# A change to a kernel

A Trainium2 kernel in raw Bass. Each change is traced through the code before it is run; then its result is given, and at the end why.

## The inputs

The reference program's inputs, by name, type and shape:

~~~text
x: float32 [12500, 128]
src: int32 [200000]
dst: int32 [200000]
edge_attr_4: float32 [200000, 4]
edge_attr_64: float32 [200000, 64]
edge_weight: float32 [200000]
node_vec1: float32 [12500, 1]
L0_gnn_W_self: float32 [128, 128]
L0_gnn_b_self: float32 [128]
L0_gnn_W_neigh: float32 [128, 128]
L0_gnn_b_neigh: float32 [128]
L0_gnn_scale: float32 [256]
L0_gnn_offset: float32 [256]
L1_gnn_W_sc0: float32 [32, 32]
L1_gnn_W_sc1: float32 [32, 32]
L1_gnn_W_l1_0: float32 [32, 32]
L1_gnn_W_l1_1: float32 [32, 32]
L1_gnn_W_fc1: float32 [64, 64]
L1_gnn_W_fc2: float32 [64, 128]
L1_gnn_W_l2_A0: float32 [32, 32]
L1_gnn_W_l2_B0: float32 [32, 32]
L1_gnn_W_l2_C1: float32 [32, 32]
L1_gnn_W_l2_D1: float32 [32, 32]
L1_gnn_W_l3_A: float32 [32, 1]
L1_gnn_W_l3_B: float32 [32, 1]
~~~

## The kernel

This version passes the check below. Parts that the changes do not touch are left out, as marked.

~~~python
import concourse.bass as bass
from concourse import mybir
from contextlib import ExitStack
F32 = mybir.dt.float32
I32 = mybir.dt.int32
ALU = mybir.AluOpType
ACT = mybir.ActivationFunctionType
AX = mybir.AxisListType
P = 128
N = 12500
E = 200000
D = 128
MUL = 32
EF = 64
TH = 4
HE = P * TH
TS = 2 * TH
SG = 2 * HE
NSG = -(-E // SG)
NFULL = E // SG
LAST = E - SG
TWICE = NFULL * SG - LAST
NH = 2 * NSG
IDLE = TWICE // HE * TH
W = 40
NT = max(N + W + 4, -(-N // 512) * 512)
FAR = 1.0e6
NP = P
CB = 4
BN = NP * CB
NB = -(-N // BN)
NPADB = NB * BN
PLAST = (N - (NB - 1) * BN) // CB
# ... lines 34 to 46 stand in the diff
HLAST = (N - (NHB - 1) * HB) // HC
def sweep(eng, body, first, last, lo, hi, ring=UN):
    for s in range(first, lo):
        body(s, s // ring, s % ring)
    with eng.Fori(lo // ring, hi // ring) as q:
        for j in range(ring):
            body(q * ring + j, q, j)
    for s in range(hi, last):
        body(s, s // ring, s % ring)
def at(s, q, j, back, ring=UN):
    return s - back, q + (j - back) // ring, (j - back) % ring
def settle(eng, mark):
    eng.sem_inc(mark, 1)
def done(eng, signal, step, back=0):
    if not isinstance(step, int) or step >= back:
        eng.wait_ge(signal, step - back + 1)
def uses(eng, signal, rnd, each):
    if not isinstance(rnd, int) or rnd > 0:
        eng.wait_ge(signal, rnd * each)
def refine(dve, v, r0, t, r, steps, m):
    dve.scalar_tensor_tensor(out=t[:, 0, :], in0=r0, scalar=-0.5, in1=v, op0=ALU.mult, op1=ALU.mult).then_inc(steps, 1)
    dve.wait_ge(steps, m * 3 + 1)
    dve.tensor_tensor(t[:, 1, :], t[:, 0, :], r0, ALU.mult).then_inc(steps, 1)
    dve.wait_ge(steps, m * 3 + 2)
    dve.scalar_tensor_tensor(out=r, in0=t[:, 1, :], scalar=1.5, in1=r0, op0=ALU.add, op1=ALU.mult).then_inc(steps, 1)
    dve.wait_ge(steps, m * 3 + 3)
def graph_layers(nc, a, out):
    with ExitStack() as ctx:
        def sb(name, shape, dt=F32):
            return ctx.enter_context(nc.sbuf_tensor(name, shape, dt))
        def sem(name):
            return ctx.enter_context(nc.semaphore(name))
        def bank(name, shape, scope):
            return scope.enter_context(nc.psum_tensor(name, shape, F32))
        base_d = nc.dram_tensor("base_scratch", (N, D), F32, kind="Internal").ap()
        f_d = nc.dram_tensor("f_scratch", (NPADB, D), F32, kind="Internal").ap()
        xs_d = nc.dram_tensor("xs_scratch", (NPADB, 2 * D), F32, kind="Internal").ap()
        passed, cleared, z_st = sem("passed"), sem("cleared"), [sem(f"sums_zeroed{i}") for i in range(NTAB)]
        sums_d = [nc.dram_tensor(f"sums_scratch{i}", (NPAD, D), F32, kind="Internal").ap() for i in range(NTAB)]
        ang_d = nc.dram_tensor("angle_scratch", (1, NPADB), F32, kind="Internal").ap()
        hid_d = nc.dram_tensor("hid_scratch", (NSG * P, TS // 2 * P), F32, kind="Internal").ap()
        dstf = sb("dstf", [P, NH, TH])
# ... lines 89 to 95 stand in the diff
        iota_f = sb("iota_f", [P, P])
        ident = sb("ident", [P, P])
        ones = sb("ones", [P, P])
        self_wT = sb("self_wT", [P, D])
        neigh_wT = sb("neigh_wT", [P, D])
        node_w = sb("node_w", [P, 2 * D])
        fc1_w = sb("fc1_w", [P, 2 * EF])
        fc2_w = sb("fc2_w", [P, 2 * D])
        lin_w = sb("lin_w", [P, 5, D])
        bias4 = sb("bias4", [1, 2, CB, D])
        vecs = sb("vecs", [P, 4, D])
        attr = sb("attr", [NP, NB * CB])
        attr_s = sb("attr_s", [NP, NB * CB])
        attr_h = sb("attr_h", [NP, NHB * HC])
        ZPART = NPAD * D // P // ZSPLIT
        assert ZPART * ZSPLIT * P == NPAD * D
# ... lines 112 to 121 left out
        srow_p = early.enter_context(nc.sbuf_tensor("srow_first", [P, NPRE, SG], I32))
# ... lines 123 to 125 left out
        with ExitStack() as s0:
            def tmp(name, shape, dt=F32):
                return s0.enter_context(nc.sbuf_tensor(name, shape, dt))
# ... lines 129 to 133 left out
            part_f = tmp("part_f", [P, 1])
            w_nat = tmp("w_nat", [P, 2, D])
            rows = tmp("rows", [1, 4, D])
# ... lines 137 to 163 left out
            with nc.Block() as block:
                @block.sync
                def _(sp):
# ... lines 167 to 171 left out
                    for g in range(NPRE):
# ... lines 173 to 175 left out
                        sp.dma_start(srow_p[:, g, :],
                                     a["src"][of_g].rearrange("(o e) -> o e", o=1).to_broadcast([P, SG])).then_inc(first_ld[g], 16)
# ... lines 178 to 183 left out
                    sp.dma_start(rows[:, 0:2, :], a["L0_gnn_scale"].rearrange("(o b d) -> o b d", o=1, b=2)).then_inc(wts_in, 16)
                    sp.dma_start(rows[:, 2:4, :], a["L0_gnn_offset"].rearrange("(o b d) -> o b d", o=1, b=2)).then_inc(wts_in, 16)
# ... lines 186 to 191 left out
                    sp.dma_start(attr_r[0:NB - 1, :, :].rearrange("b p c -> b (p c)"),
                                 a["node_vec1"][0:(NB - 1) * BN].rearrange("(b n) o -> b (n o)", b=NB - 1)).then_inc(wts_in, 16)
                    sp.dma_start(attr_r[NB - 1:NB, 0:PLAST, :].rearrange("b p c -> b (p c)"),
                                 a["node_vec1"][(NB - 1) * BN:N].rearrange("(b n) o -> b (n o)", b=1)).then_inc(wts_in, 16)
                    sp.dma_start(attr_rh[0:NHB - 1, :, :].rearrange("b p c -> b (p c)"),
                                 a["node_vec1"][0:(NHB - 1) * HB].rearrange("(b n) o -> b (n o)", b=NHB - 1)).then_inc(wts_in, 16)
                    sp.dma_start(attr_rh[NHB - 1:NHB, 0:HLAST, :].rearrange("b p c -> b (p c)"),
                                 a["node_vec1"][(NHB - 1) * HB:N].rearrange("(b n) o -> b (n o)", b=1)).then_inc(wts_in, 16)
                @block.scalar
                def _(act):
# ... lines 202 to 204 left out
                    for i in range(NTAB):
                        for z in range(ZSPLIT):
                            act.dma_start(sums_d[i].rearrange("(p r) d -> p (r d)", p=P)[:, z * ZPART:(z + 1) * ZPART],
                                          zeros[:, :]).then_inc(z_st[i], 16)
                @block.gpsimd
                def _(pool):
# ... lines 211 to 217 left out
                    pool.memset(ident[:, :], 0.0).then_inc(idn, 1)
# ... lines 219 to 222 left out
                    pool.affine_select(out=ident[:, :], in_=ident[:, :], compare_op=ALU.not_equal, fill=1.0,
                                       base=0, pattern=[[-1, P]], channel_multiplier=1).then_inc(idf, 1)
                @block.vector
                def _(dve):
                    step = 0
                    def link(ins):
                        nonlocal step
                        step += 1
                        ins.then_inc(step0, 1)
                        dve.wait_ge(step0, step)
# ... lines 233 to 238 stand in the diff
                    dve.tensor_copy(dst_r[:, 3, :], dst_i[:, 3, :]).then_inc(rows_f, 1)
                    dve.wait_ge(rows_f, 2)
                    dve.tensor_reduce(ext[:, 0, :], dst_r[:, :, :], AX.X, ALU.min)
                    dve.tensor_reduce(ext[:, 1, 0:3], dst_r[:, 0:3, :], AX.X, ALU.max)
                    link(dve.scalar_tensor_tensor(out=own[:, :], in0=dst_r[:, 3, :], scalar=FAR, in1=dst_r[:, 3, :],
                                                  op0=ALU.is_lt, op1=ALU.mult))
                    link(dve.tensor_reduce(ext[:, 1, 3:4], own[:, :], AX.X, ALU.max))
                    link(dve.tensor_tensor(span[:, :], ext[:, 1, :], ext[:, 0, :], ALU.subtract))
                    dve.wait_ge(idf, 1)
                    dve.tensor_tensor(diag[:, :, :], ident[0:98, None, 0:98].to_broadcast([98, 4, 98]),
                                      ext[:, 0, :, None].to_broadcast([98, 4, 98]), ALU.mult).then_inc(diag_d, 1)
                    dve.tensor_reduce(span1[:, :], span[:, :], AX.X, ALU.max).then_inc(span_d, 1)
# ... lines 251 to 257 stand in the diff
                    link(dve.tensor_scalar(tot[:, 1:2], tot[:, 0:1], 1.0 / W, 0.5 + 0.25 / W, ALU.mult, ALU.add))
                    link(dve.tensor_scalar(tot[:, 2:3], tot[:, 1:2], ROUND, ROUND, ALU.add, ALU.subtract))
                    dve.tensor_copy(npass_i[:, :], tot[:, 2:3])
                    dve.wait_ge(rows_t, 1)
                    for k in range(TH):
# ... lines 263 to 266 left out
                    link(dve.tensor_scalar(base0[:, :], ps_b[:, :], float(N), None, ALU.min))
                    dve.tensor_copy(base[:, :], base0[:, :])
                    dve.tensor_copy(base_i[:, :], base0[0:1, :])
                    dve.tensor_scalar(more[:, 0:1], tot[:, 2:3], 1.5, None, ALU.is_gt)
                    link(dve.tensor_scalar(floor[:, :], iota_f[0:1, 0:NHB - 1], float(HB), None, ALU.mult))
                    dve.tensor_tensor(under[:, 4:NH - 4].rearrange("o (h c) -> o h c", c=2 * UN),
                                      base0[0:1, 4:NH - 4].rearrange("o (h c) -> o h c", c=2 * UN),
                                      floor[:, :, None].to_broadcast([1, NHB - 1, 2 * UN]), ALU.is_lt)
                    link(dve.tensor_scalar(under[:, NH - 4:NH], base0[0:1, NH - 4:NH], float((NHB - 1) * HB), None, ALU.is_lt))
# ... lines 276 to 293 left out
                def _(pe):
# ... lines 295 to 304 left out
                    pe.transpose(ps_s[:, :], span1[:, :], ident[0:98, 0:98]).then_inc(span_t, 1)
# ... lines 306 to 312 left out
                    pe.matmul(ps_v[:, :, :], ones[0:1, :], rows[:, :, :], start=True, stop=True).then_inc(wT_d, 1)
        def rows_of(t, b):
            n = used(b) * CB if t.shape[0] < NPADB else BN
            return t[bass.ds(b * BN, n), :].rearrange("(p c) d -> p (c d)", c=CB)
        def used(b):
            return PLAST if isinstance(b, int) and b == NB - 1 else NP
        def flat(tile):
            return tile.rearrange("p c d -> p (c d)")
        def live(b):
            return not isinstance(b, int) or 0 <= b < NB
# ... lines 323 to 328 left out
        def live_sg(s):
            return not isinstance(s, int) or 0 <= s < NSG
        def live_self(b):
            return not isinstance(b, int) or 0 <= b < NHB
        assert NHB * UN == NSG
        with ExitStack() as s2:
            def tmp(name, shape, dt=F32):
                return s2.enter_context(nc.sbuf_tensor(name, shape, dt))
            def sem(name):
                return s2.enter_context(nc.semaphore(name))
            src_s = tmp("src_s", [P, UN, TS], I32)
            srow_s = tmp("srow_s", [P, UN, SG], I32)
            ew_s = tmp("ew_s", [P, UN, TS])
            xw_s = tmp("xw_s", [W, UN, 2, D])
# ... lines 343 to 351 stand in the diff
            vals = tmp("vals", [P, UN, TS, D])
            past = tmp("past", [P, NH, TH])
            e64_s = tmp("e64_s", [P, UN, TS, EF])
            eT = tmp("eT", [P, 2, TS // 2, P])
# ... lines 356 to 371 left out
            ps_n = [bank(f"ps_n{i}", [W, TH, P], s2) for i in range(2)]
            ps_v = [bank(f"ps_v{i}", [P, TH, D], s2) for i in range(2)]
            ps_t = bank("ps_et", [P, TS // 2, P], s2)
            ps_h = [bank(f"ps_eh{i}", [P, TS // 2, P], s2) for i in range(2)]
# ... lines 376 to 382 stand in the diff
            hid_st = [sem(f"n_hid_st{i}") for i in range(UN)]
            e_tr, e_eT, e_fc1, e_sig, e_hid = sem("e_tr"), sem("e_eT"), sem("e_fc1"), sem("e_sig"), sem("e_hid")
            x_ld, res_st = sem("self_x_ld"), sem("self_res_st")
            w_in, w_scaled = sem("late_w_in"), sem("late_w_scaled")
            s_keep = sem("self_keep")
            s_tr, s_xT, s_mm, s_relu = sem("self_tr"), sem("self_xT"), sem("self_mm"), sem("self_relu")
# ... lines 389 to 402 stand in the diff
                    @block.sync
                    def _(sp):
                        def loads(s, q, j):
                            b0 = sp.value_load(near_i[0:1, bass.ds(s * 2, 1)], min_val=0, max_val=N - W)
                            b1 = sp.value_load(near_i[0:1, bass.ds(s * 2 + 1, 1)], min_val=0, max_val=N - W)
                            e0 = first_edge(sp, s)
                            done(sp, n_to, s, UN)
                            settle(sp, passed)
                            done(sp, n_psv, s, UN)
                            settle(sp, passed)
                            if not is_first(s):
                                sp.dma_start(src_s[:, j, :].rearrange("p (h k) -> p h k", h=2),
                                             edges_of(a["src"], e0, False)).then_inc(ld[j], 16)
                                sp.dma_start(srow_s[:, j, :],
                                             a["src"][bass.ds(e0, SG)].rearrange("(o e) -> o e", o=1).to_broadcast([P, SG])).then_inc(ld[j], 16)
                                sp.dma_start(ew_s[:, j, :].rearrange("p (h k) -> p h k", h=2),
                                             edges_of(a["edge_weight"], e0, False)).then_inc(ld[j], 16)
                            sp.dma_start(xw_s[:, j, 0, :], a["x"][bass.ds(b0, W), :]).then_inc(xw_ld[j], 16)
                            sp.dma_start(xw_s[:, j, 1, :], a["x"][bass.ds(b1, W), :]).then_inc(xw_ld[j], 16)
                            done(sp, e_tr, s, UN)
                            if not is_first(s):
                                sp.dma_start(e64_s[:, j, :, :].rearrange("p (h k) e -> p h (k e)", h=2),
                                             edges_of(a["edge_attr_64"], e0, True)).then_inc(e64_ld[j], 16)
# ... lines 426 to 429 left out
                        def late_weights():
                            n = 0
                            def put(to, fro):
                                nonlocal n
                                sp.dma_start(to, fro).then_inc(w_in, 16)
# ... lines 435 to 450 left out
                        def body(s, q, j):
                            if isinstance(s, int) and s == NSG - UN:
                                late_weights()
                            if live_sg(s):
                                loads(s, q, j)
                                if j == 2:
                                    done(sp, s_xT, q, 1)
                                    done(sp, s_keep, q, 1)
                                    sp.dma_start(x_in[0:self_used(q), :, :].rearrange("p c d -> p (c d)"),
                                                 self_rows(a["x"], self_used(q), q)).then_inc(x_ld, 16)
                            if j == 3 and live_self(q - 2):
                                done(sp, s_res, q - 2)
                                sp.dma_start(self_rows(base_d, self_used(q - 2), q - 2),
                                             res[0:self_used(q - 2), :, :].rearrange("p c d -> p (c d)")).then_inc(res_st, 16)
                            m, r, i = at(s, q, j, 3)
                            if live_sg(m):
                                done(sp, e_hid, m)
                                sp.dma_start(hid_d[bass.ds(m * P, P), :],
                                             hid[:, i, :, :].rearrange("p t e -> p (t e)")).then_inc(hid_st[i], 16)
                        sweep(sp, body, 0, NSG + 2 * UN, 8, 192)
                        for i in range(UN):
                            sp.wait_ge(hid_st[i], 16 * len(range(i, NSG, UN)))
                        sp.wait_ge(res_st, 16 * NHB)
                    @block.vector
                    def _(dve):
                        def self_statistics(b):
# ... lines 477 to 479 left out
                            last.then_inc(s_stat, 1)
                            dve.wait_ge(s_stat, b * 2 + 1)
# ... lines 482 to 484 left out
                            last.then_inc(s_stat, 1)
                            dve.wait_ge(s_stat, b * 2 + 2)
                            dve.tensor_scalar(var[:, :], mv[:, :, 1], 1e-9, None, ALU.add).then_inc(s_var, 1)
                        def self_result(b):
                            done(dve, s_sd, b)
                            dve.reciprocal(r0[:, :], sd[:, :]).then_inc(s_rs, 1)
# ... lines 491 to 495 left out
                            last.then_inc(s_cen, 1)
                            done(dve, s_cen, b)
                            dve.tensor_tensor(hn[:, :, :], hn[:, :, :], vecs[0:NP, 0, None, :].to_broadcast([NP, HC, D]),
                                              ALU.mult).then_inc(s_hn, 1)
                            done(dve, s_hn, b)
                            done(dve, s_keep, b)
                            dve.tensor_tensor(hn[:, :, :], hn[:, :, :], x_keep[:, :, :], ALU.add).then_inc(s_add, 1)
                            done(dve, s_add, b)
                            uses(dve, res_st, b, 16)
                            dve.tensor_tensor(res[:, :, :], hn[:, :, :], offs[:, None, :].to_broadcast([NP, HC, D]),
                                              ALU.add).then_inc(s_res, 1)
                        def late_weights():
                            dve.wait_ge(w_in, 16 * 24)
# ... lines 509 to 514 left out
                            dve.tensor_scalar(fc2_w[:, :], fc2_w[:, :], 1.0 / 8.0, None, ALU.mult).then_inc(w_scaled, 1)
                            dve.wait_ge(w_scaled, 1)
# ... lines 517 to 523 left out
                        def body(s, q, j):
# ... lines 525 to 532 left out
                        def edge_part(s, q, j):
                            k = j % 2
                            first = is_first(s)
                            rows = (srow_p if first else srow_s)[:, j, :].rearrange("p (h e k) -> p h k e", h=2, k=TH)
# ... lines 537 to 539 left out
                            else:
                                uses(dve, ld[j], loads_so_far(q, j), 48)
                            done(dve, n_to, s, 1)
                            dve.tensor_copy(srcf[:, :], (src_p if first else src_s)[:, j, :]).then_inc(n_srcf, 1)
                            done(dve, n_hot, s, 1)
                            dve.tensor_tensor(rel[:, :, :], dst0[:, bass.ds(s * 2, 2), :],
                                              near0[:, bass.ds(s * 2, 2), None].to_broadcast([P, 2, TH]),
# ... lines 547 to 555 stand in the diff
                                last = dve.tensor_scalar(hot[:, k, t, :], iota_f[:, 0:W],
# ... lines 557 to 575 stand in the diff
                            done(dve, e_sig, s)
                            uses(dve, hid_st[j], q, 16)
                            dve.scalar_tensor_tensor(out=hid[:, j, :, :], in0=sig[:, k, :, :], scalar=1.679,
                                                     in1=ps_h[k][:, :, :], op0=ALU.mult, op1=ALU.mult).then_inc(e_hid, 1)
                        sweep(dve, body, 0, NSG + 3, 4, 192)
                        dve.tensor_scalar(base[:, :], base[:, :], float(W), None, ALU.add).then_inc(n_bases, 1)
                        dve.wait_ge(n_bases, 1)
                        dve.tensor_tensor(past[:, :, :], dst0[:, :, :], base[:, :, None].to_broadcast([P, NH, TH]),
                                          ALU.is_lt).then_inc(n_bases, 1)
                        dve.tensor_scalar(near0[:, :], base[:, :], float(N - W), None, ALU.min).then_inc(n_bases, 1)
                        dve.wait_ge(n_bases, 3)
                        dve.scalar_tensor_tensor(out=dst0[:, :, :], in0=past[:, :, :], scalar=FAR, in1=dst0[:, :, :],
                                                 op0=ALU.mult, op1=ALU.add).then_inc(n_bases, 1)
# ... lines 589 to 591 left out
                    def _(pe):
                        def body(s, q, j):
                            m, r, i = at(s, q, j, 1)
                            if live_sg(m):
# ... lines 596 to 599 left out
                                for t in range(TS):
                                    last = pe.matmul(ps_v[t // TH][:, t % TH, :], near[:, k, t, :], xw_s[:, i, t // TH, :],
                                                     start=True, stop=True)
                                last.then_inc(n_psv, 1)
                            if live_sg(s):
# ... lines 605 to 608 left out
                                else:
                                    uses(pe, e64_ld[j], loads_so_far(q, j), 16)
                                done(pe, e_eT, s, 1)
                                for t in range(TS // 2):
                                    last = pe.transpose(ps_t[:, t, :], e64[:, j, 2 * t:2 * t + 2, :].rearrange("p t e -> p (t e)"),
                                                        ident[:, :])
                                last.then_inc(e_tr, 1)
# ... lines 616 to 624 stand in the diff
                                pe.matmul(ps_h[k][:, :, :], fc1_w[:, :], eT[:, k, :, :], start=True, stop=True).then_inc(e_fc1, 1)
                            if j == 3 and live_self(q):
                                uses(pe, x_ld, q + 1, 16)
                                done(pe, s_xT, q, 1)
                                for c in range(HC):
                                    last = pe.transpose(ps_self[:, 0, c, 0:NP], x_in[:, c, :], ident[0:NP, 0:NP])
                                last.then_inc(s_tr, 1)
                            if j == 0 and live_self(q - 1):
                                done(pe, s_xT, q - 1)
                                done(pe, s_relu, q - 1, 1)
                                pe.matmul(ps_self[0:NP, 1, :, :], ones[0:1, 0:NP], bias4[:, 0, 0:HC, :], start=True, stop=False,
                                          skip_group_check=True)
                                for c in range(HC):
                                    last = pe.matmul(ps_self[0:NP, 1, c, :], xT[:, c, :], self_wT[:, :], start=False,
                                                     stop=(c == HC - 1), skip_group_check=True)
                                last.then_inc(s_mm, 1)
                        sweep(pe, body, 0, NSG + 1, 4, 192)
                    @block.scalar
                    def _(act):
                        def body(s, q, j):
                            m, r, i = at(s, q, j, 1)
                            if live_sg(m):
# ... lines 647 to 650 left out
                                act.copy(vals[:, i, TH:TS, :], ps_v[1][:, :, :]).then_inc(n_vals, 1)
                            if live_sg(s):
# ... lines 653 to 655 left out
                                act.copy(eT[:, k, :, :], ps_t[:, :, :]).then_inc(e_eT, 1)
# ... lines 657 to 659 left out
                                act.copy(near[:, k, TH:TS, :], ps_n[1][:, :, :]).then_inc(n_near, 1)
                                done(act, e_fc1, s)
                                done(act, e_hid, s, 2)
                                act.activation(sig[:, k, :, :], ps_h[k][:, :, :], ACT.Sigmoid).then_inc(e_sig, 1)
                            if j == 3 and live_self(q):
                                uses(act, x_ld, q + 1, 16)
                                done(act, s_add, q, 1)
                                act.copy(x_keep[:, :, :], x_in[:, :, :]).then_inc(s_keep, 1)
                                done(act, s_tr, q)
                                done(act, s_mm, q, 1)
                                act.copy(xT[:, :, :], ps_self[:, 0, :, 0:NP]).then_inc(s_xT, 1)
                            if j == 0 and live_self(q - 1):
                                done(act, s_mm, q - 1)
                                done(act, s_cen, q - 1, 1)
                                act.activation(h[:, :, :], ps_self[0:NP, 1, :, :], ACT.Relu).then_inc(s_relu, 1)
                            if j == 1 and live_self(q - 1):
                                done(act, s_var, q - 1)
                                done(act, s_rs, q - 1, 1)
                                act.activation(sd[:, :], var[:, :], ACT.Sqrt).then_inc(s_sd, 1)
# ... lines 679 to 706 stand in the diff
                nc.all_engine_barrier(sems_to_clear=range(nums[0], nums[0] + len(nums)))
        early.close()
        g_stage, g_tr, g_lin, g_th, g_arg, g_trig = (sem("g_stage"), sem("g_tr"), sem("g_lin"), sem("g_th"), sem("g_arg"),
                                                     sem("g_trig"))
        g_xs, g_sin, g_t, g_y, g_st, g_var = sem("g_xs"), sem("g_sin"), sem("g_t"), sem("g_y"), sem("g_st"), sem("g_var")
# ... lines 712 to 721 left out
                                                  e_seg, e_sums, e_lin, e_add1, e_add, e_bases,
                                                  g_stage, g_tr, g_lin, g_th, g_arg, g_trig, g_xs, g_sin, g_t, g_y,
                                                  g_st, g_var, g_sd, g_rs, g_nw, g_nb, g_o, g_out]
        table = sb("table", [P, 2, NT])
        with ExitStack() as s3:
# ... lines 727 to 733 stand in the diff
            y = tmp("y_m", [NP, 2, CB, D])
            pack = tmp("pack", [NP, UN, CB, 2, D])
            f_sb = tmp("f_sb", [NP, UN, CB, D])
            x1T = tmp("x1T", [P, 2, CB, NP])
            st6 = tmp("st6_m", [NP, 2, CB, 6])
# ... lines 739 to 743 left out
            rs = tmp("rs_m", [NP, 2, CB])
            ps_m = [bank(f"ps_mm{i}", [NP, CB, D], s3) for i in range(2)]
            ps_n = bank("ps_mn", [P, CB, P], s3)
            ps_t = bank("ps_mt", [P, CB, P], s3)
            ps_f = [bank(f"ps_mf{i}", [NP, CB, 2 * D], s3) for i in range(2)]
# ... lines 749 to 755 stand in the diff
            m_var = [sem("m_var_h"), sem("m_var_y")]
            m_sd = [sem("m_sd_h"), sem("m_sd_y")]
            m_nw = [sem("m_nw_h"), sem("m_nw_y")]
            m_rs = [sem("m_rs_h"), sem("m_rs_y")]
            m_cen, m_hs, m_y, m_x1 = sem("m_cen"), sem("m_hs"), sem("m_y"), sem("m_x1")
            m_tr, m_x1T, m_f, m_pk = sem("m_tr"), sem("m_x1T"), sem("m_f"), sem("m_pk")
            def quad(r, i):
                return r * (TR // UN) + i // UN, i % UN
            with nc.Block() as block:
                @block.sync
                def _(sp):
# ... lines 767 to 794 stand in the diff
                            done(pool, m_x1, m, 2)
                            pool.tensor_tensor(y[:, i % 2, :, :], h[:, i % 2, :, :],
                                               vecs[0:NP, 1, None, :].to_broadcast([NP, CB, D]), ALU.mult).then_inc(m_hs, 1)
# ... lines 798 to 813 stand in the diff
                            k = i % 2
                            done(pe, m_nT, b)
                            done(pe, m_relu, b, 2)
                            pe.matmul(ps_m[k][:, :, :], ones[0:1, 0:NP], bias4[:, 1, :, :], start=True, stop=False,
                                      skip_group_check=True)
                            for c in range(CB):
                                last = pe.matmul(ps_m[k][:, c, :], nT[:, k, c, :], neigh_wT[:, :],
                                                 start=False, stop=(c == CB - 1), skip_group_check=True)
                            last.then_inc(m_mm, 1)
                        m, r, i = at(s, q, j, 5, TR)
                        if live(m):
                            done(pe, m_x1, m)
                            done(pe, m_x1T, m, 1)
                            for c in range(CB):
                                last = pe.transpose(ps_t[:, c, 0:NP], pack[:, i % UN, c, 0, :], ident[0:NP, 0:NP])
# ... lines 829 to 838 left out
                def _(act):
# ... lines 840 to 846 left out
                    def body(b, q, j):
                        if live(b):
                            act.copy(clear[:, bass.ds(b * (2 * NT // NB), 2 * NT // NB)], blank[:, :]).then_inc(cleared, 1)
                            done(act, m_sum, b)
                            done(act, m_mm, b, 2)
                            act.copy(nT[:, j % 2, :, :], ps_n[:, :, 0:NP]).then_inc(m_nT, 1)
# ... lines 853 to 865 left out
                        if live(m):
                            done(act, m_pk, m)
                            act.dma_start(rows_of(xs_d, m), pack[:, i, :, :, :].rearrange("p c g d -> p (c g d)")).then_inc(pk_st[i], 16)
                            act.dma_start(rows_of(f_d, m), flat(f_sb[:, i, :, :])).then_inc(pk_st[i], 16)
# ... lines 870 to 880 left out
                    for i in range(UN):
                        act.wait_ge(pk_st[i], 32 * len(range(i, NB, UN)))
                @block.vector
                def _(dve):
                    def statistics(m, rows, which, eps):
# ... lines 886 to 895 left out
                        dve.tensor_scalar(var[:, which, :], mv[:, which, :, 1], eps, None, ALU.add).then_inc(m_var[which], 1)
# ... lines 897 to 905 left out
                    def body(b, q, j):
# ... lines 907 to 921 left out
        with ExitStack() as s4:
            def tmp(name, shape, dt=F32):
                return s4.enter_context(nc.sbuf_tensor(name, shape, dt))
# ... lines 925 to 930 left out
            hot = tmp("hot1", [P, 2, TS, 4, W])
# ... lines 932 to 969 left out
            with nc.Block() as block:
                @block.vector
                def _(dve):
# ... lines 973 to 975 left out
                    dve.wait_ge(cleared, NB)
            npass = nc.values_load(nsum_i[0:1, 0:1], min_val=1, max_val=N // W + 2)
            with nc.Fori(0, npass):
                with nc.Block() as block:
                    @block.sync
                    def _(sp):
                        def body(s, q, j):
# ... lines 983 to 989 left out
                            sp.dma_start(hid[:, j, :, :].rearrange("p t e -> p (t e)"), hid_d[bass.ds(s * P, P), :]).then_inc(hid_ld[j], 16)
# ... lines 991 to 994 left out
                    def _(pool):
                        def body(s, q, j):
# ... lines 997 to 999 left out
                            for t in range(idle_tiles(s), TS):
                                pool.indirect_dma_start(
                                    out=fg[:, j, t, :], out_offset=None, in_=f_d,
                                    in_offset=bass.IndirectOffsetOnAxis(ap=src_s[:, j, t:t + 1], axis=0)).then_inc(gath[j], 16)
                        sweep(pool, body, 0, NSG, 4, 192)
                        for i in range(UN):
                            pool.wait_ge(gath[i], 16 * (TS * len(range(i, NSG, UN)) - (IDLE if i == (NSG - 1) % UN else 0)))
                        pool.dma_reset(range(min(x.num for x in gath), max(x.num for x in gath) + 1))
                    @block.tensor
                    def _(pe):
                        def body(s, q, j):
# ... lines 1011 to 1019 left out
                            if live_sg(m):
# ... lines 1021 to 1024 left out
                                for t in range(TS):
                                    hf = t // TH
# ... lines 1027 to 1053 left out
                    def _(act):
                        def body(s, q, j):
# ... lines 1056 to 1100 left out
                    def _(dve):
                        def from_sums(hb):
# ... lines 1103 to 1106 left out
                            dve.tensor_scalar(th[:, :], ps_ang[:, :], 0.1, None, ALU.mult).then_inc(g_lin, 1)
# ... lines 1108 to 1126 left out
                        def combined(hb):
                            done(dve, g_trig, hb)
                            dve.tensor_tensor(sin_a[:, :], trig[:, 0, :], attr_h[:, bass.ds(hb * HC, HC)], ALU.mult).then_inc(g_sin, 1)
                            dve.wait_ge(g_sin, hb * 2 + 1)
                            dve.tensor_scalar(sin_a[:, :], sin_a[:, :], 1.0 / 32.0, None, ALU.mult).then_inc(g_sin, 1)
# ... lines 1132 to 1157 left out
                            dve.tensor_scalar(var[:, :], mv[:, :, 1], 1e-5, None, ALU.add).then_inc(g_var, 1)
                        def normalised(hb):
# ... lines 1160 to 1163 left out
                            dve.scalar_tensor_tensor(out=nb[:, :], in0=mv[:, :, 0], scalar=-1.0,
                                                     in1=rs[:, :], op0=ALU.mult, op1=ALU.mult).then_inc(g_nb, 1)
                        def body(s, q, j):
                            if live_sg(s):
                                k = j % 2
                                done(dve, e_raw, s, 1)
                                dve.tensor_tensor(rel[:, :, :], dstf[:, bass.ds(s * 2, 2), :],
                                                  base[:, bass.ds(s * 2, 2), None].to_broadcast([P, 2, TH]),
                                                  ALU.subtract).then_inc(e_rel, 1)
                                done(dve, e_rel, s)
                                done(dve, e_hot, s, 2)
                                dve.tensor_tensor(raw[:, k, :, :], iota_f[:, None, 0:W].to_broadcast([P, TS, W]),
                                                  rel[:, :, :].rearrange("p h k -> p (h k)")[:, :, None].to_broadcast([P, TS, W]),
                                                  ALU.is_equal).then_inc(e_raw, 1)
                                done(dve, e_fc2, s)
                                if idle_tiles(s):
                                    dve.wait_ge(gath[j], 16 * (TS * (q + 1) - IDLE))
# ... lines 1181 to 1190 left out
                            if live_sg(m):
# ... lines 1192 to 1198 left out
                                dve.tensor_tensor(to, ps_c[i % 2][:, :, 0, :], to, ALU.add).then_inc(e_add1, 1)
                                done(dve, e_add1, m)
                                to = table[:, :, bass.ds(b1, W)]
                                dve.tensor_tensor(to, ps_c[i % 2][:, :, 1, :], to, ALU.add).then_inc(e_add, 1)
                            elif j == 3 and live_self(q - 2):
                                from_sums(q - 2)
                            if j == 0 and live_self(q - 2):
                                done(dve, e_add, m if live_sg(m) else NSG - 1)
                                done(dve, g_tr, q - 2, 1)
                                dve.tensor_copy(staged[:, :, :], table[:, :, bass.ds((q - 2) * HB, HB)]).then_inc(g_stage, 1)
# ... lines 1209 to 1215 left out
                        dve.tensor_scalar(base[:, :], base[:, :], float(W), None, ALU.add).then_inc(e_bases, 1)
                        dve.wait_ge(e_bases, 1)
                        dve.tensor_scalar(base_i[:, :], base[0:1, :], float(N), None, ALU.min).then_inc(e_bases, 1)
# ... lines 1219 to 1239 left out
~~~

## The check

Each version is built for the chip and then run in the instruction-level simulator with its race detector on. The run must end, and the outputs must be finite and agree with the reference within bounds. A version can fail by a data race, a semaphore race, a deadlock, NaN or inf, wrong values, a read of memory that it has not written, or a refusal by the build. The simulator fills memory that was never written with NaN and refuses most reads of bytes that still belong to an earlier tile.

## Change 1, to the kernel above

~~~diff
--- before.py
+++ after.py
@@ -34,13 +34,12 @@
 ROUND = 12582912.0
 PI = 3.14159250
 TWO_PI = (6.28125, 1.9340515136718750e-3, 1.2556635e-6)
-NTAB = 4
+NTAB = 2
 ZSPLIT = 3
 NPRE = 2
-HEAD = 3
 NPAD = 99 * P
 UN = 4
-TR = 8
+TR = 4
 HC = 2
 HB = NP * HC
 NHB = -(-N // HB)
@@ -89,7 +88,7 @@
         base0 = sb("base0", [P, NH])
         base = sb("base", [P, NH])
         base_i = sb("base_i", [1, NH], I32)
-        lower = sb("lower", [P, P])
+        upto = sb("upto", [P, TH, P])
         spare = sb("spare", [P, 1])
         npass_i = sb("npass_i", [1, 1], I32)
         nsum_i = sb("nsum_i", [1, 1], I32)
@@ -233,6 +232,7 @@
                     dve.memset(dst_i[:, 3, :], int(FAR)).then_inc(far_set, 1)
                     dve.memset(zeros[:, ZPART // 2:ZPART], 0.0).then_inc(z_set, 1)
                     dve.memset(lin_f[:, :, :], 0.0)
+                    dve.memset(upto[:, 0:TH - 1, :], 1.0)
                     dve.wait_ge(dst_in, 16)
                     dve.tensor_copy(dst_r[:, 0:3, :], dst_i[:, 0:3, :]).then_inc(rows_f, 1)
                     dve.wait_ge(dst2_in, 32)
@@ -251,7 +251,7 @@
                     dve.wait_ge(idn, 4)
                     dve.tensor_copy(iota_f[:, :], iota_i[:, :])
                     link(dve.tensor_copy(part_f[:, :], part_i[:, :]))
-                    dve.tensor_scalar(lower[:, :], iota_f[:, :], part_f[:, 0:1], None, ALU.is_lt)
+                    dve.tensor_scalar(upto[:, TH - 1, :], iota_f[:, :], part_f[:, 0:1], None, ALU.is_le)
                     dve.tensor_scalar(spare[:, :], part_f[:, :], float(N), None, ALU.add)
                     dve.wait_ge(span_t, 1)
                     link(dve.tensor_reduce(tot[:, 0:1], ps_s[:, :], AX.X, ALU.max))
@@ -343,9 +343,8 @@
             srcf = tmp("srcf", [P, TS])
             rel = tmp("rel0", [P, 2, TH])
             hot = tmp("hot0", [P, 2, TS, W])
-            same = tmp("same", [P, 2, TS, P])
-            junk = tmp("junk", [P, TS, P])
-            before = tmp("before", [P, TS])
+            same = [tmp(f"same{t}", [P, 2, 2, t + 1, P]) for t in range(TH)]
+            upon = tmp("upon", [P, TS])
             away = tmp("away", [P, 2, TS])
             to_i = tmp("to_i", [P, UN, TS], I32)
             near = tmp("near", [W, 2, TS, P])
@@ -376,7 +375,7 @@
             ld = [sem(f"n_ld{i}") for i in range(UN)]
             xw_ld = [sem(f"n_xw_ld{i}") for i in range(UN)]
             added = [sem(f"n_added{i}") for i in range(NTAB)]
-            n_srcf, n_rel, n_hot, n_same, n_before = sem("n_srcf"), sem("n_rel"), sem("n_hot"), sem("n_same"), sem("n_before")
+            n_srcf, n_rel, n_hot, n_same = sem("n_srcf"), sem("n_rel"), sem("n_hot"), sem("n_same")
             n_away, n_away2, n_to, n_psn, n_near = sem("n_away"), sem("n_away2"), sem("n_to"), sem("n_psn"), sem("n_near")
             n_psv, n_vals, n_scat, n_bases = sem("n_psv"), sem("n_vals"), sem("n_scat"), sem("n_bases")
             e64_ld = [sem(f"n_e64_ld{i}") for i in range(UN)]
@@ -389,14 +388,13 @@
             s_stat, s_var, s_cen, s_hn, s_add, s_sd = (sem("self_stat"), sem("self_var"), sem("self_cen"), sem("self_hn"),
                                                        sem("self_add"), sem("self_sd"))
             s_rs, s_nw, s_res = sem("self_rs"), sem("self_nw"), sem("self_res")
-            sems0 = [w_in, w_scaled, x_ld, res_st, s_tr, s_xT, s_mm, s_relu, s_stat, s_var, s_keep, s_cen, s_hn, s_add, s_sd, s_rs, s_nw, s_res] + ld + xw_ld + added + e64_ld + hid_st + [e_tr, e_eT, e_fc1, e_sig, e_hid] + [n_srcf, n_rel, n_hot, n_same, n_before, n_away, n_away2, n_to, n_psn, n_near,
+            sems0 = [w_in, w_scaled, x_ld, res_st, s_tr, s_xT, s_mm, s_relu, s_stat, s_var, s_keep, s_cen, s_hn, s_add, s_sd, s_rs, s_nw, s_res] + ld + xw_ld + added + e64_ld + hid_st + [e_tr, e_eT, e_fc1, e_sig, e_hid] + [n_srcf, n_rel, n_hot, n_same, n_away, n_away2, n_to, n_psn, n_near,
                                           n_psv, n_vals, n_scat, n_bases]
-            PER = TS // NTAB
             def is_first(s):
                 return isinstance(s, int) and s < NPRE
             def loads_so_far(q, j):
                 return q if j < NPRE else q + 1
-            assert IDLE % NTAB == 0 and IDLE % 2 == 0
+            assert IDLE == TH
             npass = nc.values_load(npass_i[0:1, 0:1], min_val=1, max_val=N // W + 1)
             with nc.Fori(0, npass):
                 with nc.Block() as block:
@@ -547,9 +545,14 @@
                                               ALU.subtract).then_inc(n_rel, 1)
                             done(dve, n_srcf, s)
                             done(dve, n_psn, s, 2)
+                            settle(dve, passed)
+                            done(dve, n_away2, s, 1)
                             for t in range(TS):
-                                last = dve.tensor_scalar(same[:, k, t, :], rows[:, t // TH, t % TH, :], srcf[:, t:t + 1], None,
-                                                         ALU.is_equal)
+                                hf, i = t // TH, t % TH
+                                last = dve.scalar_tensor_tensor(out=same[i][:, k, hf, :, :], in0=rows[:, hf, 0:i + 1, :],
+                                                                scalar=srcf[:, t:t + 1], in1=upto[:, TH - 1 - i:TH, :],
+                                                                op0=ALU.is_equal, op1=ALU.mult,
+                                                                accum_out=upon[:, t:t + 1])
                             last.then_inc(n_same, 1)
                             done(dve, n_rel, s)
                             for t in range(TS):
@@ -557,19 +560,11 @@
                                                          rel[:, t // TH, t % TH:t % TH + 1], weight[:, t:t + 1],
                                                          ALU.is_equal, ALU.mult)
                             last.then_inc(n_hot, 1)
-                            done(dve, n_before, s, 1)
-                            done(dve, n_away2, s, 1)
-                            for t in range(TS):
-                                last = dve.scalar_tensor_tensor(out=junk[:, t, :], in0=rows[:, t // TH, t % TH, :],
-                                                                scalar=srcf[:, t:t + 1], in1=lower[:, :],
-                                                                op0=ALU.is_equal, op1=ALU.mult,
-                                                                accum_out=before[:, t:t + 1])
-                            last.then_inc(n_before, 1)
                             dve.tensor_scalar(away[:, 0, :], srcf[:, :], -1.0, spare[:, 0:1], ALU.mult, ALU.add).then_inc(n_away, 1)
-                            done(dve, n_before, s)
+                            done(dve, n_same, s)
                             done(dve, n_away, s)
-                            dve.scalar_tensor_tensor(out=away[:, 1, :], in0=before[:, :], scalar=1.0, in1=away[:, 0, :],
-                                                     op0=ALU.min, op1=ALU.mult).then_inc(n_away2, 1)
+                            dve.scalar_tensor_tensor(out=away[:, 1, :], in0=upon[:, :], scalar=1.0, in1=away[:, 0, :],
+                                                     op0=ALU.is_gt, op1=ALU.mult).then_inc(n_away2, 1)
                             done(dve, n_away2, s)
                             done(dve, n_scat, s, 3)
                             dve.tensor_tensor(to_i[:, j, :], away[:, 1, :], srcf[:, :], ALU.add).then_inc(n_to, 1)
@@ -616,9 +611,11 @@
                                 done(pe, n_same, s)
                                 done(pe, n_hot, s)
                                 done(pe, n_near, s, 1)
-                                for t in range(TS):
-                                    last = pe.matmul(ps_n[t // TH][:, t % TH, :], hot[:, k, t, :], same[:, k, t, :],
-                                                     start=True, stop=True)
+                                for hf in range(2):
+                                    for i in reversed(range(TH)):
+                                        last = pe.matmul(ps_n[hf][:, 0:i + 1, :], hot[:, k, hf * TH + i, :],
+                                                         same[i][:, k, hf, :, :], start=(i == TH - 1), stop=(i == 0),
+                                                         skip_group_check=True)
                                 last.then_inc(n_psn, 1)
                                 done(pe, e_eT, s)
                                 done(pe, e_hid, s, 2)
@@ -679,28 +676,24 @@
                         sweep(act, body, 0, NSG + 2, 4, 192)
                     @block.gpsimd
                     def _(pool):
-                        def adds_so_far(i, s, t):
-                            return (s - 1) * PER + t // NTAB + len(range(i, TS, HEAD) if i < HEAD else ())
                         def body(s, q, j):
                             done(pool, n_to, s)
                             done(pool, n_vals, s)
-                            head = isinstance(s, int) and s == 0
-                            for t in range(IDLE if isinstance(s, int) and s == NSG - 1 else 0, TS):
-                                i = t % HEAD if head else t % NTAB
-                                n = t // HEAD if head else adds_so_far(i, s, t)
-                                if isinstance(s, int) and s == NSG - 1:
-                                    n = adds_so_far(i, s, 0) + (t - IDLE) // NTAB
-                                if isinstance(n, int) and n == 0:
-                                    pool.wait_ge(z_st[i], 16 * ZSPLIT)
+                            for hf in range(2):
+                                if hf == 0 and isinstance(s, int) and s == NSG - 1:
+                                    continue
+                                if isinstance(s, int) and s == 0:
+                                    pool.wait_ge(z_st[hf], 16 * ZSPLIT)
                                 else:
-                                    pool.wait_ge(added[i], n * 16)
-                                settle(pool, n_scat if t == TS - 1 else passed)
-                                pool.indirect_dma_start(
-                                    out=sums_d[i], out_offset=bass.IndirectOffsetOnAxis(ap=to_i[:, j, t:t + 1], axis=0),
-                                    in_=vals[:, j, t, :], in_offset=None, compute_op=ALU.add).then_inc(added[i], 16)
+                                    pool.wait_ge(added[hf], s * TH * 16)
+                                settle(pool, n_scat if hf == 1 else passed)
+                                for t in range(hf * TH, (hf + 1) * TH):
+                                    pool.indirect_dma_start(
+                                        out=sums_d[hf], out_offset=bass.IndirectOffsetOnAxis(ap=to_i[:, j, t:t + 1], axis=0),
+                                        in_=vals[:, j, t, :], in_offset=None, compute_op=ALU.add).then_inc(added[hf], 16)
                         sweep(pool, body, 0, NSG, 4, 192)
-                        for i in range(NTAB):
-                            pool.wait_ge(added[i], 16 * (adds_so_far(i, NSG, 0) - IDLE // NTAB))
+                        pool.wait_ge(added[0], 16 * TH * (NSG - 1))
+                        pool.wait_ge(added[1], 16 * TH * NSG)
                         pool.dma_reset(range(min(x.num for x in added), max(x.num for x in added) + 1))
                 nums = sorted(x.num for x in sems0)
                 assert nums == list(range(nums[0], nums[0] + len(nums)))
@@ -727,7 +720,7 @@
             def tmp(name, shape, dt=F32):
                 return s3.enter_context(nc.sbuf_tensor(name, shape, dt))
             b_in = tmp("b_in", [NP, UN, CB, D])
-            t_in = tmp("t_in", [NP, TR, CB, D])
+            t_in = tmp("t_in", [NP, TR, NTAB, CB, D])
             blank = tmp("blank", [P, 2 * NT // NB])
             nT = tmp("nT", [P, 2, CB, NP])
             h = tmp("h_m", [NP, 2, CB, D])
@@ -749,7 +742,6 @@
             b_ld = [sem(f"m_b_ld{i}") for i in range(UN)]
             pk_st = [sem(f"m_pk_st{i}") for i in range(UN)]
             t_ld = [sem(f"m_t_ld{i}") for i in range(TR)]
-            t_acc = [sem(f"m_t_acc{i}") for i in range(TR)]
             m_sum, m_blank = sem("m_sum"), sem("m_blank")
             m_nT, m_mm, m_relu = sem("m_nT"), sem("m_mm"), sem("m_relu")
             m_st = [sem("m_stat_h"), sem("m_stat_y")]
@@ -767,28 +759,19 @@
                     def body(b, q, j):
                         if live(b):
                             done(sp, m_sum, b, TR)
-                            sp.dma_start(flat(t_in[0:used(b), j, :, :]), rows_of(sums_d[0], b)).then_inc(t_ld[j], 16)
-                        m, r, i = at(b, q, j, 7, TR)
+                            for t in range(NTAB):
+                                sp.dma_start(flat(t_in[0:used(b), j, t, :, :]), rows_of(sums_d[t], b)).then_inc(t_ld[j], 16)
+                        m, r, i = at(b, q, j, 3, TR)
                         r, i = quad(r, i)
                         if live(m):
                             done(sp, m_y, m, UN)
                             sp.dma_start(flat(b_in[0:used(m), i, :, :]), rows_of(base_d, m)).then_inc(b_ld[i], 16)
-                    sweep(sp, body, 0, NB + 7, 16, 24, TR)
+                    sweep(sp, body, 0, NB + 3, 8, 24, TR)
                 @block.gpsimd
                 def _(pool):
                     pool.memset(blank[:, :], 0.0).then_inc(m_blank, 1)
                     def body(b, q, j):
-                        for t in range(1, NTAB):
-                            m, r, i = at(b, q, j, 2 * t - 1, TR)
-                            if live(m):
-                                if t == 1:
-                                    uses(pool, t_ld[i], r + 1, 16)
-                                else:
-                                    pool.wait_ge(t_acc[i], r * 48 + 16 * (t - 1))
-                                settle(pool, passed)
-                                pool.dma_start(flat(t_in[0:used(m), i, :, :]), rows_of(sums_d[t], m),
-                                               accum_op=ALU.add).then_inc(t_acc[i], 16)
-                        m, r, i = at(b, q, j, 10, TR)
+                        m, r, i = at(b, q, j, 0, TR)
                         r, i = quad(r, i)
                         if live(m):
                             done(pool, m_cen, m)
@@ -798,16 +781,18 @@
                             done(pool, m_hs, m)
                             uses(pool, b_ld[i], r + 1, 16)
                             pool.tensor_tensor(y[:, i % 2, :, :], y[:, i % 2, :, :], b_in[:, i, :, :], ALU.add).then_inc(m_y, 1)
-                    sweep(pool, body, 0, NB + 10, 16, 24, TR)
+                    sweep(pool, body, 0, NB, 8, 24, TR)
                 @block.tensor
                 def _(pe):
                     def body(s, q, j):
                         b = s
                         if live(b):
-                            uses(pe, t_acc[j], q + 1, 16 * (NTAB - 1))
+                            uses(pe, t_ld[j], q + 1, 16 * NTAB)
                             done(pe, m_nT, b, 1)
                             for c in range(CB):
-                                last = pe.transpose(ps_n[:, c, :], t_in[:, j, c, :], ident[:, :])
+                                for t in range(NTAB):
+                                    last = pe.matmul(ps_n[:, c, :], t_in[:, j, t, c, :], ident[:, :],
+                                                     start=(t == 0), stop=(t == NTAB - 1))
                             last.then_inc(m_sum, 1)
                         b, r, i = at(s, q, j, 1, TR)
                         if live(b):
~~~

### Trace

1. Hunks in order.
   - Constants: `NTAB` 4 to 2, `TR` 8 to 4, `HEAD` gone.
   - `lower` [P,P] becomes `upto` [P,4,P], with a memset of planes 0..2 and `is_le` in plane 3.
   - `same` becomes four tiles `[P,2,2,t+1,P]`; `junk` and `before` go; `upon` is new.
   - Semaphore `n_before` goes, also from `sems0`; the assert becomes `IDLE == TH`.
   - DVE: one `scalar_tensor_tensor` per tile writes `same[i]` and `upon`; `away` uses `is_gt`.
   - PE: four accumulating matmuls per half into `ps_n[hf]`.
   - Pool: four indirect adds per half into `sums_d[hf]`, with one wait per half.
   - Merge phase: `t_in` gets an NTAB axis, the tables are loaded by SP and summed on PE, `t_acc` goes, lags and sweep bounds change.

2. Constants. E=200000, SG=1024, so NSG=196, NFULL=195, LAST=198976, TWICE=704, and IDLE = 704//512*4 = 4 = TH. The assert holds. `n_before` leaves both its declaration and `sems0`, so the numbers stay contiguous.

3. `upto`. Planes 0..2 are memset by DVE in the first block. Plane 3 is written after `link(dve.tensor_copy(part_f...))`, which also comes behind the `iota_f` copy. For tile i, `upto[:, TH-1-i:TH, :]` has i+1 planes: i=0 takes only the `is_le` plane, i=3 takes three planes of ones and then `is_le`. The shapes match `rows[:, hf, 0:i+1, :]` and `same[i][:, k, hf]`, each [128,i+1,128]. All operands are SBUF starting at partition 0, so no quadrants differ.

4. Meaning. `same[i][p,kk,e']` is 1 when the source matches and (kk<i or e'<=p). `upon` therefore counts equal sources at or before edge (i,p), itself included. `is_gt 1.0` marks each edge except the first of its source in the half. The matmul gives column (kk,e') the sum of its own and all later equal edges, so the first edge carries the full sum. The values are right for that edge; the others go to row N+p.

5. PSUM flags. Does a partial-width accumulation lose bits? The i=3 matmul has start=True over 4*128=512 columns, the whole bank. Then i=2 adds to 384, i=1 to 256, i=0 to 128 with stop. The Trainium skill's PSUM page says a matmul without `first_mm` adds where the bit is set; all bits were set by the first. Sound. In the PE body, the reused `i` comes after the printed use in `xw_s[:, i, ...]`.

6. DVE reuse. `same[..][k]` waits `done(dve, n_psn, s, 2)`: at s=2 that is n_psn>=1, matmuls of s=0. `upon` waits `done(dve, n_away2, s, 1)`: at s=1, n_away2>=1, its last reader. The readers come after `done(dve, n_same, s)`. `away[:,0]` is also covered by that earlier n_away2 wait. `n_to` still follows everything that reads `srow_s` and `srcf`. At s=0 all these back-waits vanish and the current waits are met by earlier instructions.

7. Space. `same` was 8192 B and is 4*10*512=20480; `upto` adds 1536 over `lower`; `junk` and `before` free 4128 and `upon` costs 32. Growth is about 9.5 KiB in the s2 scope; that total cannot be formed from the printed lines. `t_in` is 16384 B both ways.

8. Pool counts. s=0: waits `z_st[0]` and `z_st[1]` at 48. s=1: added[0]>=64 and added[1]>=64, exactly the four adds of s=0 per half. s=100: 6400. s=195: half 0 is skipped, added[1]>=12480. End waits are 64*195=12480 and 64*196=12544, both equal to what is issued. Each wait asks for all increments issued so far, so sharing one semaphore among four DMAs is not ambiguous.

9. `n_scat`. DVE overwrites `to_i[:, j]` at s after n_scat>=s-2, raised by pool step s-3 after added[1]>=(s-3)*64, with added[0]>=(s-3)*64 earlier in the same step. Scatters of s-4 have landed. No hazard here.

10. Are the four adds of one half ordered with each other? The loop is `for t in range(hf * TH, (hf + 1) * TH): pool.indirect_dma_start(out=sums_d[hf], ..., compute_op=ALU.add)`, with no wait between t=0,1,2,3. The removed code had `pool.wait_ge(added[i], n * 16)` before each later add on a table. The Trainium skill's DMA page says an accumulating DMA reads its destination and writes it later, even on one ring, and that only the earlier semaphore orders two.

11. Do their rows meet? First edges of a source are unique within 512 edges, so rows below N do not collide. The remaining edges go to `spare`, N + p, with no term for the tile: `to_i = src + (N + p - src)`. If partition 17 is a repeat in tile 1 and again in tile 2, both add to row 12517 of the same table. With sources spread over 12500 nodes, a half holds about 512*511/2/12500 = 10 repeats; about 45 pairs each share a partition with chance 1/128, some 0.3 per half, and 391 halves are issued. A meeting is practically certain for such data. A whole-table view of the indirect output collides already at s=0, t=0 and 1.

12. Does the collision change an output? `rows_of(sums_d[t], b)` at b=24 reads 53 partitions of 4 rows, ending at 12500. Rows from N upward are not read there, so values stay right, but two read-modify-writes still touch the same DRAM bytes unordered.

13. Merge phase. SP loads both tables of block b into slot b%4 after m_sum of b-4; PE waits `uses(pe, t_ld[j], q + 1, 32)`, round 0 giving 32. The matmul with `ident` as moving operand transposes and sums: each c has start then stop before the next c, so the bank-wide bit clear harms nothing. Block 24 uses slot 0, whose partitions 53..127 keep block 20's finite rows. Sweeps 8..24 by 4 are whole rounds.

14. Merge ordering. Base load of m is at SP step m+3, needing m_sum(m-1) and m_y(m-4); Pool's y(m) needs it and x1(m-2). PE at step s wants x1(s-5), which needs SP step s-2, already possible. No cycle shows. Unchanged sweeps of the other engines are left out.

15. Weighing. Counts, PSUM flags, buffer reuse and values close. The remaining fault is the unordered adds in one half: `sums_d[hf]` is accumulated by four DMAs with no wait, overlapping at spare rows N+p. The forecast is a data race report on that DRAM table. The doubt is whether the detector follows indirect destinations, or orders same-queue DMAs.

Verdict before the run: it fails with a data race (chance of passing: 42 in 100).

### Result

The version failed with a data race.

~~~text
RaceCondition: Single-core race (core 0)
READ(sums_scratch1) without proper synchronization with prior op WRITE(sums_scratch1) that updates n_added1 to 240, but this READ only waited on n_added1 >= 192. Both are SDMA packets (numbered per (queue, engine) ring, over the whole run, in the order their producers registered them): prior is packet #30 on SWDGE queue 0 (qPoolDynamic) engine 11; current is packet #31 on SWDGE queue 0 (qPoolDynamic) engine 11: same ring (engine 11), but no packet from #30 up to (not including) #31 carries DMB, and a bit on the later packet itself orders nothing before it. Remedy: DMB on the earlier packet (or [cut]
Prior Instruction I-2443 :  PL DMACopy out=[dt.float32@sums_scratch1_set:[[128, 12672], [1, 128]]] in=[dt.float32@vals_set+3840:[[4096, 128], [1, 128]], dt.int32@to_i_set+30:[[32, 128], [1, 1]], R[Pool_last_index_2441]] queue=qPoolDynamic mode=Copy oob_is_err=True cce_op=AluOpType.add single_packet=False ant_dge_precooked=False  update:S[n_added1]+=16
Current Instruction I-2446 :  PL DMACopy out=[dt.float32@sums_scratch1_set:[[128, 12672], [1, 128]]] in=[dt.float32@vals_set+3968:[[4096, 128], [1, 128]], dt.int32@to_i_set+31:[[32, 128], [1, 1]], R[Pool_last_index_2444]] queue=qPoolDynamic mode=Copy oob_is_err=True cce_op=AluOpType.add single_packet=False ant_dge_precooked=False  update:S[n_added1]+=16
~~~

## Trying a fix

Steps 10 and 11 found it. `to_i_set+30` and `+31` are j=3, t=6 and t=7. At s=3, n_added1 goes 192, 208, 224, 240, while both adds share the wait for 192. Spare rows need a tile term, which keeps one wait per half. The message is cut.

~~~diff
--- before.py
+++ after.py
@@ -38,5 +38,5 @@
 ZSPLIT = 3
 NPRE = 2
-NPAD = 99 * P
+NPAD = 102 * P
 UN = 4
 TR = 4
@@ -90,5 +90,5 @@
         base_i = sb("base_i", [1, NH], I32)
         upto = sb("upto", [P, TH, P])
-        spare = sb("spare", [P, 1])
+        spare = sb("spare", [P, TS])
         npass_i = sb("npass_i", [1, 1], I32)
         nsum_i = sb("nsum_i", [1, 1], I32)
@@ -253,5 +253,6 @@
                     link(dve.tensor_copy(part_f[:, :], part_i[:, :]))
                     dve.tensor_scalar(upto[:, TH - 1, :], iota_f[:, :], part_f[:, 0:1], None, ALU.is_le)
-                    dve.tensor_scalar(spare[:, :], part_f[:, :], float(N), None, ALU.add)
+                    for t in range(TS):
+                        dve.tensor_scalar(spare[:, t:t + 1], part_f[:, :], float(N + t % TH * P), None, ALU.add)
                     dve.wait_ge(span_t, 1)
                     link(dve.tensor_reduce(tot[:, 0:1], ps_s[:, :], AX.X, ALU.max))
@@ -313,5 +314,5 @@
                     pe.matmul(ps_v[:, :, :], ones[0:1, :], rows[:, :, :], start=True, stop=True).then_inc(wT_d, 1)
         def rows_of(t, b):
-            n = used(b) * CB if t.shape[0] < NPADB else BN
+            n = used(b) * CB if t.shape[0] != NPADB else BN
             return t[bass.ds(b * BN, n), :].rearrange("(p c) d -> p (c d)", c=CB)
         def used(b):
@@ -561,5 +562,6 @@
                                                          ALU.is_equal, ALU.mult)
                             last.then_inc(n_hot, 1)
-                            dve.tensor_scalar(away[:, 0, :], srcf[:, :], -1.0, spare[:, 0:1], ALU.mult, ALU.add).then_inc(n_away, 1)
+                            dve.scalar_tensor_tensor(out=away[:, 0, :], in0=srcf[:, :], scalar=-1.0, in1=spare[:, :],
+                                                     op0=ALU.mult, op1=ALU.add).then_inc(n_away, 1)
                             done(dve, n_same, s)
                             done(dve, n_away, s)
~~~

Each tile of a half gets its own 128 spare rows, up to row 13011 of 13056, and first-edge rows are already distinct, so the four adds touch disjoint rows. `NPAD` now exceeds `NPADB`, so `rows_of` must test inequality to keep the short last block. `102` still divides by `ZSPLIT`. The zero source likely grows by 512 bytes per partition. Left-out uses of `NPAD` or `spare`, and a hidden fault in the merge phase, remain the risks. Chance of passing: 76 in 100.

The patched version passed the check.

The run confirms that distinct spare rows within a half clear the race while the four adds still share one wait; no run tested the hunks alone, and the patched version was not run on a chip. The patch cures the fault for the check and adds no wait. It gives up 384 more rows per sums table. The 512 bytes per partition for the zero source were a guess at left-out lines. No other printed place shows this slip.

## Why change 1 failed

Adds that share one wait must have disjoint destination rows, spare rows included. The Trainium skill's DMA page says an accumulate reads its destination and writes it later, and that another write landing in between is lost, even from the same ring. Before the change, `pool.wait_ge(added[i], n * 16)` before each later add on a table protected them. The failing merge reads only rows below 12500, so by the code a lost spare-row addition changes no output.

On a chip. Only the checker objects to this; by the code and the pages no harm to the result on a chip follows (not run).

The trace in hindsight. The deciding steps that hold are 10 and 11: no wait inside the half, and `N + p` without a tile term. Step 12 also holds: the rows are never read by the merge. Recounted: 391 halves, about 10 repeats, 9728 B growth, end waits 12480 and 12544. Step 7 is loose in placing all of that growth in the s2 scope: `upto` is allocated with `sb` outside it, so 1536 B of it lie in the outer scope and 8192 B in s2. The runs settle step 15's doubts: the checker does not order this READ after the prior WRITE on one ring by queue alone, and it follows indirect destinations, since the patched version passes with the adds still sharing a wait. Step 11's whole-table alternative therefore does not hold. Its estimate assumed spread-out sources. Steps 7 and 14 left the scope's total and the other engines' sweeps open, as not printed; the passing run shows no fault there.

To carry over. When waits between indirect accumulating DMAs into one table are batched, check that all destination rows of the batch differ, dump rows included; one dump row per partition serves only one DMA in flight.
